# A change to a kernel

A Trainium2 kernel in raw Bass. Each change is traced through the code before it is run; then its result is given, and at the end why.

## The kernel

This version passes the check below. Parts that the changes do not touch are left out, as marked.

~~~python
import numpy as np
import concourse.bass as bass
from concourse import mybir
from contextlib import ExitStack
F32 = mybir.dt.float32
BF16 = mybir.dt.bfloat16
I32 = mybir.dt.int32
ALU = mybir.AluOpType
ACT = mybir.ActivationFunctionType
AX = mybir.AxisListType
P = 128
D = 128
# ... lines 13 to 18 left out
QUAD = 4
RING = 4
DEEP = 8
UNROLL = 8
BEHIND = 3
PIECE = 7
EARLY = 2
GROUP = 16
# ... lines 27 to 53 left out
        whole = -(-edges // P) + 1
# ... lines 55 to 58 left out
def wait(eng, sem, value):
    if isinstance(value, int) and value <= 0:
        return
    eng.wait_ge(sem, value)
def build(nc, sz, a):
    NB, NS, T = sz.blocks, sz.slots, sz.tiles
    NQ, PARTS = sz.quads, sz.parts
    LIVE = sz.live
    ctx = ExitStack()
    with ctx:
        def sb(name, shape, dt=F32):
            return ctx.enter_context(nc.sbuf_tensor(name, shape, dt))
        def sem(name):
            return ctx.enter_context(nc.semaphore(name))
        def dram(name, shape, dt=F32):
            return nc.dram_tensor(name, shape, dt, kind="Internal").ap()
        tab2 = dram("tab2", (NS * P, 2 * D))
        tab1 = dram("tab1", (NS * P, D))
# ... lines 77 to 80 left out
        reld = dram("reld", (T, P), BF16)
# ... lines 82 to 84 left out
        X = sb("X", [P, NS, D])
        H = sb("H", [P, NS, D])
# ... lines 87 to 93 left out
        SCR = sb("SCR", [P, 3072])
        S = sb("S", [P, RING, QUAD, P])
        ST = sb("ST", [P, 2, QUAD, P])
# ... lines 97 to 101 left out
        ident = sb("ident", [P, P])
        iota = sb("iota", [P, P])
        MASK = sb("MASK", [P, NS, TYPES])
# ... lines 105 to 138 left out
        SRCM = MV[:, :, :, :].rearrange("p r j d -> p (r j d)")[:, 0:T]
        DSTM = MV[:, :, :, :].rearrange("p r j d -> p (r j d)")[:, T:T + sz.cols * (P + 1)].rearrange("p (c e) -> p c e", c=sz.cols)
        SRCALL = SRCM.bitcast(I32)
        RELALL = MV[:, :, :, :].rearrange("p r j d -> p (r j d)")[:, T:2 * T]
# ... lines 143 to 148 stand in the diff
        QD = [PB[1 + r][:, :].rearrange("p (j d) -> p j d", j=QUAD) for r in range(2)]
        HOP = PB[3][:, 3 * P:4 * P]
        ENDS = PB[3][0:1, 2 * P:4 * P]
        CARRIES = PB[3][:, 3 * P:3 * P + 2]
        BREAKS = PSA[:, :, :, :].rearrange("p r j d -> p (r j d)")[0:1, 0:PARTS * P]
        IOTAP = PB[0][:, 0:P]
        GATEP = PB[3][:, :].rearrange("p (j d) -> p j d", j=QUAD)
        dve_done = sem("dve_done")
        consts = sem("consts")
        def edge_sems(n):
# ... lines 159 to 165 stand in the diff
        reg_note = "computed on the chip from the tile's position, always in range"
        def at(i, u, d, ring=RING):
            v = u + d
            i = i + v // UNROLL if v // UNROLL else i
            v %= UNROLL
            return i * UNROLL + v, v % ring, i * (UNROLL // ring) + v // ring, v
        def valid(q):
            return not isinstance(q, int) or 0 <= q < NQ
        def live(q):
            return not isinstance(q, int) or 0 <= q < LIVE
# ... lines 176 to 179 left out
        def gathered_by(q, slot, turn):
            if not isinstance(q, int):
                return (turn + 1) * QUAD * 16
            return 16 * sum(position(k) < LIVE * QUAD for n in range(slot, q + 1, RING) for k in range(n * QUAD, n * QUAD + QUAD))
# ... lines 184 to 189 left out
        LAG = sz.part_iters + 1
# ... lines 191 to 221 left out
        TURNS_ALL = sz.turns
        per_iter = UNROLL // QUAD
        WTURNS_ALL, WLIVE = sz.whole_turns, sz.whole_live
# ... lines 225 to 232 left out
        def whole_turn(i, u, d):
            return turn_at(i, u, d, WTURNS_ALL)
# ... lines 235 to 358 left out
        def cut(n, dt=F32):
# ... lines 360 to 362 left out
        ON_ACT = (NS, NS * 3 // 5, NS * 21 // 50)
# ... lines 364 to 395 left out
        order, step_b, when, due, seen = (cut(NE) for _ in range(5))
# ... lines 397 to 514 left out
        def dve_proj(dve, n, plan=None):
            s = proj[n]
            dve.sem_inc(s["inputs"], 1)
            def copy(dst, src):
                return nc.vector.tensor_scalar(dst, src, 1.0, None, ALU.mult)
            def step(b, r):
# ... lines 521 to 536 left out
                if has_block(m) and n == 1:
                    dve.wait_ge(s["evacuated"], m + 1)
                    nc.vector.bn_stats(STATS[:, bass.ds(m, 1), :].rearrange("p o k -> p (o k)"),
                                       QT[:, bass.ds(m, 1), :].rearrange("p o d -> p (o d)")).then_inc(stats_taken, 1)
# ... lines 541 to 543 left out
                if has_block(m):
                    dve.wait_ge(s["multiplied"], m + 1)
                    ps = PB[2 + rm]
# ... lines 547 to 557 left out
                    copy(STG[:, rm, :], ps[:, 0:2 * D]).then_inc(s["evacuated"], 1)
            pairs(dve, step, 2 if n == 0 else 4, PLAN_LEAD if n == 0 else 2)
            dve.wait_ge(s["evacuated"], NS)
        def sp_tiles(sp, k):
# ... lines 562 to 564 left out
            rows = slice(k * GROUP, (k + 1) * GROUP)
            sp.dma_start(flagd.rearrange("t (c k) e -> k t c e", k=ROWS_OF)[k], STARTS[rows, :, :]).then_inc(tiles_stored, 16)
            sp.dma_start(reld.rearrange("(c h t g) e -> h g t c e", h=PER_COL, t=GROUP, g=sz.chunk)[k // sz.chunk, k % sz.chunk],
                         RELB[rows, :, :]).then_inc(tiles_stored, 16)
        def sp_proj(sp, n):
            s = proj[n]
            def step(b, r):
# ... lines 572 to 576 left out
                if isinstance(b, int) and b == PLAN_LOADED:
                    sp.wait_ge(tiles_stored, STORES)
                    sp.dma_start(BROW[:, :], metad[0:1, :]).then_inc(rows_in, 16)
                sp.wait_ge(s["evacuated"], b + 1)
                sp.dma_start(tab2[bass.ds(b * P, P), :], STG[:, r, :]).then_inc(s["stored"][r], 16)
# ... lines 582 to 587 stand in the diff
        mv_loaded = [sem(f"mv_loaded{r}") for r in range(RING)]
# ... lines 589 to 595 stand in the diff
        mixed_out = sem("mixed_out")
        settled = {k: sem(k + "_gated") for k in ("dve_step", "spread_out", "rows_normed")}
        rows_stored = sem("rows_stored")
        sage = {k: sem(k + "_sage") for k in ("mean_put", "own_put", "sage_turned", "sage_copied", "sage_multiplied", "dve_step", "spread_out",
                                              "rows_normed", "gelu_out", "rows_final")}
        may_go = sem("may_go")
        MIX_STEPS = 4
        GATE_STEPS, GATE_USED, GATE_SPREAD, GATE_FACTORS = 9, 4, 7, 9
        SAGE_STEPS, SAGE_BIASED, SAGE_SPREAD, SAGE_FACTORS, SAGE_SCALED = 7, 1, 3, 5, 7
        rows_read = {0: scored["multiplied"], 2: ps[2]["agg_done"], 3: gated["multiplied"], 4: ps[4]["agg_done"]}
        PROD = SCR[:, 0:1024].rearrange("p (r j d) -> p r j d", r=2, j=QUAD)
        ABUF = SCR[:, 1024:1280].rearrange("p (r c) -> p r c", r=2)
        WMW = D + HEADS + 1
        WM = SCR[:, 1280:1280 + 2 * QUAD * WMW].rearrange("p (r j d) -> p r j d", r=2, j=QUAD)
        AE = SCR[:, 2400:2656].rearrange("p (r c) -> p r c", r=2)
        ATS = SCR[:, 2656:2912].rearrange("p (r e) -> p r e", r=2)
        LOH = SCR[:, 0:2048].bitcast(BF16).rearrange("p (r j c) -> p r j c", r=2 * RING, j=QUAD)
        HIH = SCR[:, 2048:2048 + RING * QUAD * NS].bitcast(BF16).rearrange("p (r j c) -> p r j c", r=2 * RING, j=QUAD)
        HN = SCR[:, 0:2 * D].rearrange("p (r d) -> p r d", r=2)
        HNT = SCR[:, 2 * D:4 * D].rearrange("p (r d) -> p r d", r=2)
        MIXED = SCR[:, 4 * D:8 * D].rearrange("p (r d) -> p r d", r=2)
        HC = LIVE * QUAD
        LO = FLG[:, 0:HC // 2].bitcast(BF16)
# ... lines 619 to 626 stand in the diff
        YB = SCR[:, 8 * D:10 * D].rearrange("p (r d) -> p r d", r=2)
        eps_col, minus_p = small[:, 14:15], small[:, 15:16]
        TS = MASK[:, :, :].rearrange("p b t -> p (b t)")[:, 0:32].rearrange("p (r k) -> p r k", r=2)
        ATP = PB[3][:, 0:P]
        AEP = PB[3][:, P:2 * P]
        HISTP = PB[2][:, 0:NS]
        def registers(eng, row, q, most):
            _, values = nc.values_load_multi_w_load_instructions(
                row[0:1, bass.ds(q * QUAD, QUAD)], engines=[eng.engine], min_val=0, max_val=most,
                skip_runtime_bounds_check_because=reg_note)
            return values
        def turn_block(eng, t, row=0):
            return nc.values_load(TURNS[0:1, bass.ds(row * P + t, 1)], engines=[eng.engine], min_val=0, max_val=NB if row == 0 else NB - 2,
                                  skip_runtime_bounds_check_because=reg_note)
        def whole_block(eng, t, row=0):
            return nc.values_load(WTURNS[0:1, bass.ds(row * (P // 2) + t, 1)], engines=[eng.engine], min_val=0,
                                  max_val=NB if row == 0 else NB - 2, skip_runtime_bounds_check_because=reg_note)
# ... lines 644 to 646 left out
        def line_of(tab, b):
            return tab[:, bass.ds(b, 1), :].rearrange("p o d -> p (o d)")
        def in_order(k):
            m, k = divmod(k, GROUP * sz.chunk)
            t, g = divmod(k, sz.chunk)
# ... lines 652 to 657 stand in the diff
        def pool_gathers(pool, n, rows, table):
            s = ps[n]
            ring = len(s["gathered"])
            for q in range(NQ if n == 0 else LIVE):
                slot, turn = q % ring, q // ring
                if n == 0 and all(position(k) >= LIVE * QUAD for k in range(q * QUAD, q * QUAD + QUAD)):
                    continue
                if turn:
                    pool.wait_ge(rows_read[n], q - ring + 1)
                    if n == 0:
                        pool.wait_ge(mv_stored[slot], turn * 16)
                    pool.sem_inc(may_go, 1)
                for j in range(QUAD):
                    k = q * QUAD + j if n == 0 else in_order(q * QUAD + j)
# ... lines 672 to 678 stand in the diff
        def _(pool):
            nc.gpsimd.memset(ident[:, :], 0.0).then_inc(consts, 1)
            pool.wait_ge(consts, 1)
            nc.gpsimd.affine_select(out=ident[:, :], in_=ident[:, :], compare_op=ALU.not_equal, fill=1.0,
# ... lines 683 to 688 left out
            nc.gpsimd.indirect_dma_start(
                out=DSTI, out_offset=None, in_=a["dst_pm"],
                in_offset=bass.IndirectOffsetOnAxis(ap=row_i[:, 0:1], axis=0)).then_inc(dst_loaded, 16)
            pool.wait_ge(planned, WINDOWS_KNOWN)
            pool.sem_inc(may_go, 1)
            for c in range(NC):
                for src, dst in ((a["src_win"], SRCW), (a["dst_win"], DSTW)):
                    nc.gpsimd.indirect_dma_start(
                        out=dst[:, c, :], out_offset=None, in_=src,
# ... lines 698 to 703 left out
                    nc.gpsimd.dma_start(flags[h:P - HEADS:HEADS, :, sz.span:sz.span + 1], starts[1:GROUP, :, 0:1]).then_inc(flags_in, 16)
                run = sz.chunk * GROUP
                if PARTS > 1:
                    nc.gpsimd.dma_start(LASTK[0:1, 1:PARTS], metad[2:3, run - 1:(PARTS - 1) * run:run]).then_inc(flags_in, 16)
# ... lines 708 to 714 stand in the diff
            nc.gpsimd.tensor_copy(REL[:, :], SCR[:, 0:T]).then_inc(reordered, 1)
            pool.wait_ge(planned, LAID_OUT)
            for c_ in range(NC):
                for src, dst in ((a["src_win"], SRCALL[:, c_ * P:(c_ + 1) * P]), (a["dst_win"], DSTM[:, c_, :].bitcast(I32))):
                    nc.gpsimd.indirect_dma_start(
# ... lines 720 to 728 stand in the diff
                slot = q % DEEP
                if q >= DEEP:
                    pool.wait_ge(ps[4]["agg_done"], q - DEEP + 1)
                    pool.sem_inc(may_go, 1)
                for j in range(QUAD):
                    k = q * QUAD + j
                    nc.gpsimd.indirect_dma_start(
                        out=whole_rows(q, j), out_offset=None, in_=tab1,
                        in_offset=bass.IndirectOffsetOnAxis(ap=SRCALL[:, k:k + 1], axis=0),
                    ).then_inc(ps[4]["gathered"][slot], 16)
        def sp_mixed(sp):
            def store(t, r):
                sp.wait_ge(mixed["staged"], t + 1)
                sp.sem_inc(may_go, 1)
                wait(sp, mixed_out, t * 16)
                sp.sem_inc(may_go, 1)
                b = turn_block(sp, t)
                sp.dma_start(tab2[bass.ds(b * P, P), :], MIXED[:, r, :]).then_inc(mixed_out, 16)
            for r in range(2):
                store(r, r)
            for t in range(2, TURNS_ALL // 2 * 2):
                store(t, t % 2)
            if TURNS_ALL % 2:
                store(TURNS_ALL - 1, 0)
        def sp_edge_rows(sp):
            def step(i, u):
                q, slot, turn, v = at(i, u, 0)
# ... lines 756 to 765 stand in the diff
                    sp.wait_ge(ps[3]["agg_done"], LIVE)
                    sp.sem_inc(may_go, 1)
                    sp.dma_start(BROWW, wholed).then_inc(rows_in, 16)
                due_now = turn_at(i, u, 10)
                if due_now:
# ... lines 771 to 779 stand in the diff
                wait(sp, out_stored, t * 16)
# ... lines 781 to 787 stand in the diff
            def row(q, slot):
                wait(sp, scored["st_made"], q - RING + 1)
                sp.sem_inc(may_go, 1)
                sp.dma_start(RELROW0[:, slot, :], relt.rearrange("(q r) e -> q (r e)", r=QUAD)[bass.ds(q, 1), :]
                             .to_broadcast([P, QUAD * P])).then_inc(row_loaded[slot], 16)
            def step(i, u, scores, messages):
                q, slot, _, _ = at(i, u, EARLY)
                if scores and valid(q):
                    row(q, slot)
                q, slot, turn, _ = at(i - LAG, u, 0)
                if messages and valid(q):
                    sp.wait_ge(mv_stored[slot], (turn + 1) * 16)
                    sp.sem_inc(may_go, 1)
                    wait(sp, weighted["weighted"], q - RING + 1)
                    sp.sem_inc(may_go, 1)
                    sp.dma_start(MV[:, slot, :, :].rearrange("p j d -> p (j d)"),
                                 mvd[bass.ds(q, 1), :, :].rearrange("o p f -> (o p) f")).then_inc(mv_loaded[slot], 16)
                q, slot, turn, _ = at(i, u, 0)
                if scores and valid(q):
                    sp.wait_ge(s["gathered"][slot], gathered_by(q, slot, turn))
                    sp.sem_inc(may_go, 1)
                    sp.dma_start(mvd[bass.ds(q, 1), :, :].rearrange("o p (j d) -> (o p) j d", j=QUAD),
                                 G2[:, slot, :, D:2 * D]).then_inc(mv_stored[slot], 16)
            def step_and_store(i, u, scores, messages):
                step(i, u, scores, messages)
                if i * UNROLL + u == LATE_FROM + WHOLE_STORED_AT:
                    sp.wait_ge(planned, LAID_OUT)
                    sp.sem_inc(may_go, 1)
# ... lines 816 to 824 left out
        def _(sp):
# ... lines 826 to 836 left out
            with nc.allow_non_contiguous_dma(reason="columns of a few words"):
                for dst, src in loads:
                    sp.dma_start(dst, src).then_inc(w_loaded, 16)
                sp.dma_start(X[:, :, :], a["x"].rearrange("(b p) d -> p b d", p=P)).then_inc(x_loaded, 16)
# ... lines 841 to 848 left out
            sp.wait_ge(ps[1]["rows_added"], T)
# ... lines 850 to 857 left out
            table, half_act = tab1.rearrange("(b p) d -> p b d", p=P), ON_ACT[2] // 2
            for some in (slice(0, half_act), slice(ON_ACT[2], NS), slice(half_act, ON_ACT[2])):
# ... lines 860 to 863 left out
                sp.dma_start(table[:, some, :], H[:, some, :]).then_inc(table_out, 16)
# ... lines 865 to 876 left out
            sp.wait_ge(mixed_out, 16 * TURNS_ALL)
# ... lines 878 to 885 left out
            sp.dma_start(a["out"][last * P:sz.nodes, :], X[0:sz.nodes - last * P, last, :]).then_inc(out_stored, 16)
            sp.wait_ge(out_stored, 16 * (WTURNS_ALL + 1))
        def pe_agg(pe, n, q, slot, par, rhs, width, banks=None, depth=2):
            s = ps[n]
# ... lines 890 to 894 left out
        def pe_sage(pe, i, u):
            now = whole_turn(i, u, 2)
            if now:
                t, r = now
                pe.wait_ge(sage["mean_put"], t + 1)
# ... lines 900 to 906 stand in the diff
            if now:
                t, r = now
                pe.wait_ge(sage["sage_copied"], t + 1)
                nc.tensor.matmul(SAGEP[r], TURNED[:, r, 0, :], W[:, 0:D], start=True, stop=False)
                nc.tensor.matmul(SAGEP[r], TURNED[:, r, 1, :], W[:, D:2 * D], start=False, stop=True
                                 ).then_inc(sage["sage_multiplied"], 1)
        def pe_mean(pe):
            def step(i, u):
                q, slot, turn, v = at(i, u, 0)
                pe_sage(pe, i, u)
                if q < WLIVE:
                    _, deep, round_, _ = at(i, u, 0, DEEP)
                    pe.wait_ge(ps[4]["gathered"][deep], (round_ + 1) * 64)
# ... lines 920 to 930 left out
        def pe_degree(pe):
            s, t_ = ps[2], mixed
            def step(i, u, hist):
                q, slot, turn, v = at(i, u, 0)
                now = early_turn(i, u, 3, hist)
                if now:
# ... lines 937 to 939 left out
                    nc.tensor.transpose(PB[1][:, r * P:(r + 1) * P], HN[:, r, :], ident[:, :]).then_inc(t_["turned"], 1)
                now = early_turn(i, u, 4, hist)
                if now:
# ... lines 943 to 945 left out
                    own = PB[2 + r][:, 3 * D:4 * D]
                    nc.tensor.matmul(PB[2 + r][:, :], HNT[:, r, :], W[:, 0:4 * D], start=True, stop=False, skip_group_check=True)
                    nc.tensor.matmul(own, ident[:, :], HN[:, r, :], start=False, stop=False, skip_group_check=True)
                    nc.tensor.matmul(own, ident[:, :], ROWS[:, 0, :], start=False, stop=True, skip_group_check=True
                                     ).then_inc(t_["multiplied"], 1)
# ... lines 951 to 972 left out
                _, deep, round_, _ = at(i, u, 0, DEEP)
                pe.wait_ge(s["gathered"][deep], (round_ + 1) * 64)
# ... lines 975 to 977 left out
        def _(pe):
# ... lines 979 to 1009 left out
            def step(i, u, scores, messages):
                q, slot, turn, v = at(i, u, -1)
                if scores and valid(q):
                    pe.wait_ge(s["st_made"], q + 1)
                    wait(pe, s["multiplied"], q - 1)
# ... lines 1015 to 1019 left out
                q, slot, turn, v = at(i, u, -3)
                if scores and valid(q) and v % 4 == 3:
# ... lines 1022 to 1026 left out
                    nc.tensor.transpose(ATP, ABUF[:, (v // 4) % 2, :], ident[:, :]).then_inc(s["grp_turned"], 1)
                q, slot, turn, v = at(i - LAG, u, 0)
                if isinstance(i, int) and i in hooks[1:] and u == 4:
                    pe.wait_ge(rescaled, hooks.index(i))
                if messages and valid(q) and v % 4 == 0:
# ... lines 1032 to 1038 left out
                    nc.tensor.transpose(AEP, ATS[:, (v // 4) % 2, :], ident[:, :]).then_inc(w["grp_turned"], 1)
                q, slot, turn, v = at(i - LAG, u, -3)
# ... lines 1041 to 1053 left out
            pe.wait_ge(mixed["settled"], TURNS_ALL)
            pe.wait_ge(rows_in, 16 * (1 + PARTS))
            s = gated
            def step(i, u):
                q, slot, turn, v = at(i, u, 0)
                if live(q):
                    blocks = registers(pe, BROW, q, NB)
                    pe.wait_ge(ea_loaded[slot], (turn + 1) * 64)
                    wait(pe, s["gate_done"], 2 * (q - 1))
                    for j in range(QUAD):
                        nc.tensor.matmul(QD[v % 2][:, j, :], EA[:, slot, j, :], W[:, 4 * D:5 * D], start=j == 0, stop=False,
                                         skip_group_check=True)
                    pe.wait_ge(s["st_made"], q + 1)
                    for j in range(QUAD):
# ... lines 1068 to 1075 stand in the diff
                    pe.wait_ge(s["multiplied"], q + 1)
                    pe_agg(pe, 3, q, slot, v % 2, lambda j: RHS[:, v % 2, j, :], 2 * D)
            steps(pe, step, 1)
            pe.wait_ge(w_next, 16 * 12)
            pe.wait_ge(turns_in, 32)
            pe_mean(pe)
        @block.scalar
        def _(act):
# ... lines 1084 to 1089 left out
            def normalise(src, dst, func):
# ... lines 1091 to 1093 left out
                for b in range(ON_ACT[turn_no[0] - 1]):
                    nc.scalar.activation(dst[:, b, :], src[:, b, :], func, bias=st1[:, b:b + 1],
                                         scale=st2[:, b:b + 1]).then_inc(normed, 1)
            def turn_root(s, i, u, d, every, nth, turns=TURNS_ALL):
                now = turn_at(i, u, d, turns)
                if now:
                    t, r = now
                    act.wait_ge(s["dve_step"], t * every + nth)
                    nc.scalar.activation(TS[:, r, 8:9], TS[:, r, 7:8], ACT.Sqrt, bias=eps_col).then_inc(s["spread_out"], 1)
            def act_degree(act):
                t_ = mixed
                def step(i, u, hist):
                    now = early_turn(i, u, 5, hist)
                    if now:
                        t, r = now
                        act.wait_ge(t_["multiplied"], t + 1)
                        act.sem_inc(may_go, 1)
                        if not isinstance(t, int) or t >= 2:
                            act.wait_ge(mixed_out, (t - 1) * 16)
                            act.sem_inc(may_go, 1)
                        nc.scalar.copy(line_of(QT, turn_block(act, t)), PB[2 + r][:, 2 * D:3 * D])
                        nc.scalar.copy(MIXED[:, r, :], PB[2 + r][:, 0:2 * D]).then_inc(t_["staged"], 1)
                    now = early_turn(i, u, 3, hist)
                    if now:
                        t, r = now
                        act.wait_ge(t_["turned"], t + 1)
                        wait(act, t_["multiplied"], t - 1)
                        nc.scalar.copy(HNT[:, r, :], PB[1][:, r * P:(r + 1) * P]).then_inc(t_["copied"], 1)
                    now = early_turn(i, u, 2, hist)
                    if now:
                        t, r = now
                        act.wait_ge(t_["factors"], t * 2 + 2)
                        act.sem_inc(may_go, 1)
                        if not isinstance(t, int) or t >= 2:
                            act.wait_ge(t_["multiplied"], t - 1)
                            act.sem_inc(may_go, 1)
                        nc.scalar.activation(HN[:, r, :], line_of(X, turn_block(act, t)), ACT.Relu, bias=TS[:, r, 9:10],
                                             scale=TS[:, r, 8:9]).then_inc(t_["rows_normed"], 1)
                    now = early_turn(i, u, 0, hist)
                    if now:
                        t, r = now
                        act.wait_ge(t_["dve_step"], t * MIX_STEPS + MIX_STEPS)
                        nc.scalar.activation(TS[:, r, 8:9], TS[:, r, 7:8], ACT.Sqrt, bias=eps_col).then_inc(t_["spread_out"], 1)
# ... lines 1137 to 1142 left out
            for k in range(2):
                nc.scalar.copy(W3[:, :, k * D:(k + 1) * D], PB[1 + k][:, 0:3 * D].rearrange("p (t d) -> p t d", t=3)).then_inc(w_made, 1)
# ... lines 1145 to 1147 left out
            def norm_row(b):
                line = lambda tab: tab[:, bass.ds(b, 1), 0:D].rearrange("p o d -> p (o d)")
                nc.scalar.activation(line(H), line(X), ACT.Relu, bias=st1[:, bass.ds(b, 1)],
                                     scale=st2[:, bass.ds(b, 1)]).then_inc(normed, 1)
# ... lines 1152 to 1164 left out
            def step(i, u, scores, messages):
                q, slot, turn, v = at(i - LAG, u, -1)
                if messages and valid(q) and v % 4 == 0:
                    act.wait_ge(w["grp_turned"], group_of(i - LAG, u, -1) + 1)
                    wait(act, w["weighted"], q - QUAD)
                    nc.scalar.copy(AE[:, (v // 4) % 2, :], AEP).then_inc(w["grp_copied"], 1)
                q, slot, turn, v = at(i - LAG, u, -2)
                if messages and valid(q):
                    wait(act, ps[1]["agg_done"], q - 1)
# ... lines 1174 to 1177 left out
                q, slot, turn, v = at(i, u, 0)
                if scores and valid(q):
                    act.wait_ge(row_loaded[slot], (turn + 1) * 16)
                    far = RELROW0[:, slot, :]
                    nc.scalar.activation(far, far, ACT.Square, bias=minus_p).then_inc(s["far_known"], 1)
                    wait(act, s["q_spread"], q - 1)
                    act.wait_ge(s["far_known"], q + 1)
                    nc.scalar.activation(ST[:, v % 2, :, :].rearrange("p j e -> p (j e)"), far, ACT.Relu, bias=1.0, scale=-1.0
                                         ).then_inc(s["st_made"], 1)
                q, slot, turn, v = at(i, u, -3)
                if scores and valid(q) and v % 4 == 3:
                    g = group_of(i, u, -3)
                    act.wait_ge(s["grp_turned"], g + 1)
                    nc.scalar.copy(ring_group(g), ATP).then_inc(s["grp_copied"], 1)
                q, slot, turn, v = at(i - LAG, u, 0)
                if messages and valid(q) and v % 4 == 0:
                    g = group_of(i - LAG, u, 0)
                    wait(act, w["grp_turned"], g - 1)
                    nc.scalar.copy(ATS[:, (v // 4) % 2, :], ring_group(g)).then_inc(w["grp_staged"], 1)
            layer0_steps(act, step, exponentials)
            root(ALPHA2)
            act_proj(act, 1)
            normalise(QT, QT, ACT.Identity)
            normalise(X, H, ACT.Relu)
            act.wait_ge(turns_in, 32)
# ... lines 1203 to 1213 stand in the diff
                if live(q):
                    act.wait_ge(s["pre_done"], q + 1)
                    wait(act, ps[3]["agg_done"], q - 1)
                    nc.scalar.activation(RHS[:, v % 2, :, D:2 * D], QD[v % 2], ACT.Sigmoid).then_inc(s["gate_done"], 1)
                    wait(act, s["multiplied"], q)
# ... lines 1219 to 1235 stand in the diff
            act.wait_ge(settled["rows_normed"], TURNS_ALL)
            s = sage
            act.wait_ge(turns_in, 32)
            def step(i, u):
                now = whole_turn(i, u, 2)
                if now:
                    t, r = now
                    act.wait_ge(s["sage_turned"], t + 1)
                    wait(act, s["sage_multiplied"], t - 1)
                    nc.scalar.copy(TURNED[:, r, :, :].rearrange("p k d -> p (k d)"), PB[1][:, 0:2 * P]).then_inc(s["sage_copied"], 1)
                turn_root(s, i, u, 4, SAGE_STEPS, SAGE_SPREAD, WTURNS_ALL)
                now = whole_turn(i, u, 5)
                if now:
                    t, r = now
                    act.wait_ge(s["dve_step"], t * SAGE_STEPS + SAGE_FACTORS)
                    nc.scalar.activation(YB[:, r, :], YB[:, r, :], ACT.Identity, bias=TS[:, r, 9:10],
                                         scale=TS[:, r, 8:9]).then_inc(s["rows_normed"], 1)
                now = whole_turn(i, u, 6)
                if now:
# ... lines 1255 to 1266 stand in the diff
                q, slot, turn, v = at(i, u, 0)
                n = shared_at(q, SHARED_ADD)
                if n is not None:
                    row = line_of(acc3, shared(dve, 0, n))
                    dve.wait_ge(shared_done, n + 1)
                    dve.wait_ge(ps[4]["rows_added"], (q - BEHIND) * QUAD)
                    wait(dve, shared_added, n)
                    nc.vector.tensor_tensor(row, row, SHAREDP[n % 2], ALU.add).then_inc(shared_added, 1)
                qa, aslot, _, _ = at(i, u, -BEHIND)
# ... lines 1276 to 1293 left out
            dve.wait_ge(ps[4]["rows_added"], WLIVE * QUAD)
        def degree(dve, c_, onehot, row_adder, stats, factors, out_known):
            t_ = mixed
            def step(i, u, hist):
                q, slot, turn, v = at(i, u, -BEHIND)
                add = row_adder(2, acc3, D, q, slot, banks=PSQ)
                q, slot, turn, v = at(i, u, 0)
# ... lines 1301 to 1363 left out
        def _(dve):
# ... lines 1365 to 1375 left out
            def row_adder(n, acc, width, q, par, on=True, banks=PSA):
# ... lines 1377 to 1380 left out
                def add(j):
                    rows = acc[:, bass.ds(blocks[j], 1), :].rearrange("p o d -> p (o d)")
# ... lines 1383 to 1795 left out
            def step(i, u, scores, messages):
                q, slot, turn, v = at(i - LAG, u, -4)
# ... lines 1798 to 1804 left out
                q, slot, turn, v = at(i, u, -2)
# ... lines 1806 to 1810 left out
                    v_.tensor_tensor(PROD[:, v % 2, :, :], G2[:, slot, :, 0:D], QD[v % 2], ALU.mult).then_inc(s["multiplied"], 1)
# ... lines 1812 to 1842 left out
            dve.wait_ge(ps[1]["rows_added"], T)
# ... lines 1844 to 1886 left out
            def mix_stats(s, t, r):
                b = turn_block(dve, t)
                both, x_row = line_of(acc2, b), line_of(X, b)
                c_ = TurnChain(s, t * MIX_STEPS)
                c_(v_.scalar_tensor_tensor(x_row, both[:, 0:D], OUTDEG[:, bass.ds(b, 1)], x_row, ALU.mult, ALU.add))
                dve.sem_inc(may_go, 1)
                c_(v_.tensor_scalar(both, both, 0.0, None, ALU.mult))
                dve.sem_inc(may_go, 1)
                turn_stats(c_, mixed, x_row, r)
            degree(dve, c, onehot, row_adder, mix_stats, mix_factors, out_known)
            s, s_ = gated, settled
            def chain(t, done):
                return TurnChain(s_["dve_step"], t * GATE_STEPS + done)
            def step(i, u):
                q, slot, turn, v = at(i, u, 0)
                if live(q):
                    onehot(3, q, slot)
# ... lines 1904 to 1910 stand in the diff
                    add(j)
                now = turn_at(i, u, 4)
                if now:
                    t, r = now
                    turn_factors(chain(t, GATE_SPREAD), s_, t, r)
                    dve.sem_inc(may_go, 1)
                now = turn_at(i, u, 0)
                if now:
                    t, r = now
                    both = line_of(acc2, turn_block(dve, t))
                    c_ = chain(t, 0)
                    wait(dve, ps[3]["rows_added"], tiles_by(t, 0))
                    c_(v_.tensor_scalar(both[:, D:2 * D], both[:, D:2 * D], 1e-6, None, ALU.max))
                    dve.sem_inc(may_go, 1)
                    c_(v_.reciprocal(both[:, D:2 * D], both[:, D:2 * D]))
                now = turn_at(i, u, 1)
                if now:
# ... lines 1928 to 1932 left out
                    wait(dve, ps[3]["rows_added"], tiles_by(t, QUAD))
# ... lines 1934 to 1936 left out
                if now:
# ... lines 1938 to 1941 left out
                    wait(dve, ps[3]["rows_added"], tiles_by(t, 2 * QUAD))
                    c_(v_.tensor_scalar(used, used, 0.0, None, ALU.mult))
                    dve.sem_inc(may_go, 1)
                    turn_stats(c_, s_, line_of(X, b), r)
            steps(dve, step, after(4))
            dve.wait_ge(ps[3]["rows_added"], LIVE * QUAD)
            s_ = sage
            def sage_rows(i, u):
                now = whole_turn(i, u, 7)
                if now:
# ... lines 1952 to 1955 left out
                    v_.tensor_tensor(line_of(X, b), line_of(X, b), YB[:, r, :], ALU.add).then_inc(s_["rows_final"], 1)
# ... lines 1957 to 1969 left out
                if now:
                    t, r = now
                    c_ = TurnChain(s_["dve_step"], t * SAGE_STEPS)
                    dve.wait_ge(s_["sage_multiplied"], t + 1)
# ... lines 1974 to 1977 left out
                if now:
                    t, r = now
                    wait(dve, s_["sage_turned"], t - 1)
                    wait(dve, ps[4]["rows_added"], whole_by(t))
# ... lines 1982 to 1989 left out
def kernel(x, src, dst, edge_attr_128, node_type_3, **w):
# ... lines 1991 to 1995 left out
    rows = sz.slots * P
# ... lines 1997 to 2001 left out
    def windows(v, value, before=0):
# ... lines 2003 to 2034 left out
~~~

## The check

Each version is built for the chip and then run in the instruction-level simulator with its race detector on. The run must end, and the outputs must be finite and agree with the reference within bounds. A version can fail by a data race, a semaphore race, a deadlock, NaN or inf, wrong values, a read of memory that it has not written, or a refusal by the build. The simulator fills memory that was never written with NaN and refuses most reads of bytes that still belong to an earlier tile.

## Change 1, to the kernel above

~~~diff
--- before.py
+++ after.py
@@ -143,6 +143,10 @@
         RHS = FLG[:, 0:2 * QUAD * 2 * D].rearrange("p (r j d) -> p r j d", r=2, j=QUAD)
         G2 = G[:, :].rearrange("p (r j d) -> p r j d", r=RING, j=QUAD)
         G1 = G[:, :].rearrange("p (r j d) -> p r j d", r=DEEP, j=QUAD)
+        HF = H[:, :, :].rearrange("p b d -> p (b d)")
+        half_ring = RING * QUAD * 2 * D
+        G2FAR = HF[:, 0:half_ring].rearrange("p (r j d) -> p r j d", r=RING, j=QUAD)
+        STAGED = HF[:, half_ring:half_ring + 2 * D].rearrange("p (r d) -> p r d", r=2)
         PSA = ctx.enter_context(nc.psum_tensor("PSA", [P, 2, QUAD, 2 * D], F32))
         PB = [ctx.enter_context(nc.psum_tensor(f"PB{i}", [P, 512], F32)) for i in range(4)]
         PSQ = PSA[:, :, :, :].rearrange("p r j d -> p (r j d)").rearrange("p (r j d) -> p r j d", r=BEHIND + 1, j=QUAD)
@@ -159,7 +163,7 @@
             s = {"onehot_ready": sem(f"onehot_ready_{n}")} if n != "scores" else {}
             if n != "scores":
                 s |= {k: sem(f"{k}_{n}") for k in ("agg_done", "rows_added")}
-            if n != "messages":
+            if n not in ("messages", "gated"):
                 s["gathered"] = [sem(f"gathered{r}_{n}") for r in range(DEEP if n in ("degree", "mean") else RING)]
             return s
         block = ctx.enter_context(nc.Block())
@@ -582,6 +586,9 @@
             pairs(sp, step, 0, PLAN_LEAD)
         names = ("scores", "messages", "degree", "gated", "mean")
         ps = [edge_sems(n) for n in names]
+        ps[3]["gathered"] = ps[2]["gathered"]
+        GATHERED_BEFORE = [len(range(r, LIVE, DEEP)) for r in range(DEEP)]
+        ROWS_BEFORE = NQ // RING
         scored = {k: sem(k + "_scores") for k in ("far_known", "st_made", "q_spread", "multiplied", "reduced", "grp_turned", "grp_copied")}
         row_loaded = [sem(f"row_loaded{r}_scores") for r in range(RING)]
         mv_stored = [sem(f"mv_stored{r}") for r in range(RING)]
@@ -589,7 +596,6 @@
         weighted = {k: sem(k + "_messages") for k in ("grp_staged", "grp_turned", "grp_copied", "prob_put", "weighted")}
         hist_ready = sem("hist_ready")
         gated = {k: sem(k + "_gated") for k in ("far_known", "st_made", "pre_done", "gate_done", "multiplied")}
-        rel_loaded = [sem(f"rel_loaded{r}") for r in range(2)]
         ea_loaded = [sem(f"ea_loaded{r}") for r in range(RING)]
         mixed = {k: sem(k + "_degree") for k in ("dve_step", "factors", "spread_out", "rows_normed", "turned", "copied", "multiplied", "staged",
                                                  "settled")}
@@ -619,8 +625,7 @@
         HI = FLG[:, HC // 2:HC].bitcast(BF16)
         SRCPM = FLG[:, HC:2 * HC].bitcast(I32)
         SRCTMP = FLG[:, 2 * HC:3 * HC].bitcast(I32)
-        RELROW = SCR[:, 0:512].bitcast(BF16).rearrange("p (r e) -> p r e", r=2)
-        FAR = SCR[:, 512:1024]
+        RELROW = SCR[:, 0:1024].bitcast(BF16).rearrange("p (r e) -> p r e", r=RING)
         EA = SCR[:, 1024:3072].rearrange("p (r j e) -> p r j e", r=RING, j=QUAD)
         MEANS = SCR[:, 0:4 * D].rearrange("p (r k d) -> p r k d", r=2, k=2)
         TURNED = SCR[:, 4 * D:8 * D].rearrange("p (r k d) -> p r k d", r=2, k=2)
@@ -652,6 +657,8 @@
             return m * GROUP * sz.chunk + g * GROUP + t
         def ordered(v):
             return v.rearrange("o (m g t) -> o m t g", m=PARTS, t=GROUP)
+        def gated_rows(slot):
+            return G2[:, slot, :, :] if slot < RING else G2FAR[:, slot - RING, :, :]
         def whole_rows(q, j):
             k = q * QUAD + j
             return QT[:, k, :] if k < NB else G1[:, q % DEEP, j, :]
@@ -672,7 +679,7 @@
                     if n == 0 and position(k) >= LIVE * QUAD:
                         continue
                     nc.gpsimd.indirect_dma_start(
-                        out=rows[:, slot, j, :], out_offset=None, in_=table,
+                        out=rows(slot)[:, j, :], out_offset=None, in_=table,
                         in_offset=bass.IndirectOffsetOnAxis(ap=SRC[:, k:k + 1], axis=0),
                     ).then_inc(s["gathered"][slot], 16)
         @block.gpsimd
@@ -708,7 +715,7 @@
             nc.gpsimd.memset(ACCR[:, 0:LATE], 0.0).then_inc(acc_cleared, 1)
             for r in range(2):
                 pool.wait_ge(proj[0]["stored"][r], 16 * NS // 2)
-            pool_gathers(pool, 0, G2, tab2)
+            pool_gathers(pool, 0, lambda slot: G2[:, slot, :, :], tab2)
             pool.wait_ge(ps[1]["rows_added"], T)
             nc.gpsimd.tensor_copy(SCR[:, 0:T].rearrange("p (m t g) -> p m t g", m=PARTS, t=GROUP), ordered(REL[:, :])).then_inc(reordered, 1)
             pool.wait_ge(reordered, 1)
@@ -720,9 +727,9 @@
                         out=dst, out_offset=None, in_=src,
                         in_offset=bass.IndirectOffsetOnAxis(ap=wIw[:, c_:c_ + 1], axis=0)).then_inc(windows_in, 16)
             pool.wait_ge(table_out, 48)
-            pool_gathers(pool, 2, G1, tab1)
+            pool_gathers(pool, 2, lambda slot: G1[:, slot, :, :], tab1)
             pool.wait_ge(mixed_out, 16 * TURNS_ALL)
-            pool_gathers(pool, 3, G2, tab2)
+            pool_gathers(pool, 3, gated_rows, tab2)
             pool.wait_ge(rows_stored, 16 * TURNS_ALL)
             pool.wait_ge(planned, WINDOWS_CAST + len(SOME))
             for q in range(WLIVE):
@@ -756,10 +763,10 @@
                 if live(q):
                     wait(sp, gated["pre_done"], q - RING + 1)
                     sp.sem_inc(may_go, 1)
-                    wait(sp, gated["far_known"], q - 1)
+                    wait(sp, gated["st_made"], q - RING + 1)
                     sp.sem_inc(may_go, 1)
-                    sp.dma_start(RELROW[:, v % 2, :], reld.rearrange("(q r) e -> q (r e)", r=QUAD)[bass.ds(q, 1), :]
-                                 .to_broadcast([P, QUAD * P])).then_inc(rel_loaded[v % 2], 16)
+                    sp.dma_start(RELROW[:, slot, :], reld.rearrange("(q r) e -> q (r e)", r=QUAD)[bass.ds(q, 1), :]
+                                 .to_broadcast([P, QUAD * P])).then_inc(row_loaded[slot], 16)
                     for j, first in enumerate(registers(sp, SROW, q, sz.edge_end)):
                         sp.dma_start(EA[:, slot, j, :], a["ea_t"][:, bass.ds(first, P)]).then_inc(ea_loaded[slot], 16)
                 if q == LIVE + 6:
@@ -771,9 +778,14 @@
                     t, r = due_now
                     sp.wait_ge(settled["rows_normed"], t + 1)
                     b = turn_block(sp, t)
-                    sp.dma_start(tab1[bass.ds(b * P, P), :], line_of(H, b)).then_inc(rows_stored, 16)
+                    sp.dma_start(tab1[bass.ds(b * P, P), :], STAGED[:, r, :]).then_inc(rows_stored, 16)
             steps(sp, step, after(10))
         def sp_results(sp):
+            def own(t):
+                wait(sp, sage["sage_turned"], t - 1)
+                sp.sem_inc(may_go, 1)
+                b = whole_block(sp, t)
+                sp.dma_start(MEANS[:, t % 2, 1, :], tab1[bass.ds(b * P, P), :]).then_inc(sage["own_put"], 16)
             def store(t):
                 sp.wait_ge(sage["rows_final"], t + 1)
                 sp.sem_inc(may_go, 1)
@@ -781,7 +793,12 @@
                 sp.sem_inc(may_go, 1)
                 b = whole_block(sp, t, 1)
                 sp.dma_start(a["out"][bass.ds(b * P, P), :], line_of(X, b)).then_inc(out_stored, 16)
+            sp.wait_ge(rows_stored, 16 * TURNS_ALL)
+            for t in range(2):
+                own(t)
             for t in range(WTURNS_ALL):
+                if t + 2 < WTURNS_ALL:
+                    own(t + 2)
                 store(t)
         def sp_layer0(sp):
             s = ps[0]
@@ -900,7 +917,7 @@
                 wait(pe, sage["sage_copied"], t)
                 if t:
                     pe.wait_ge(sage["dve_step"], (t - 1) * SAGE_STEPS + SAGE_BIASED)
-                pe.wait_ge(sage["own_put"], t + 1)
+                pe.wait_ge(sage["own_put"], (t + 1) * 16)
                 nc.tensor.transpose(PB[1][:, 0:P], MEANS[:, r, 0, :], ident[:, :])
                 nc.tensor.transpose(PB[1][:, P:2 * P], MEANS[:, r, 1, :], ident[:, :]).then_inc(sage["sage_turned"], 1)
             now = whole_turn(i, u, 3)
@@ -1068,8 +1085,9 @@
                         nc.tensor.matmul(QD[v % 2][:, j, :], ST[:, v % 2, j, :],
                                          QT[:, bass.ds(blocks[j], 1), :].rearrange("p o d -> p (o d)"), start=False, stop=False,
                                          skip_group_check=True)
-                    pe.wait_ge(ps[3]["gathered"][slot], (turn + 1) * 64)
-                    nc.tensor.matmul(QD[v % 2], ident[:, :], G2[:, slot, :, 0:D], start=False, stop=True,
+                    _, deep, round_, _ = at(i, u, 0, DEEP)
+                    pe.wait_ge(ps[3]["gathered"][deep], (GATHERED_BEFORE[deep] + round_ + 1) * 64)
+                    nc.tensor.matmul(QD[v % 2], ident[:, :], gated_rows(deep)[:, :, 0:D], start=False, stop=True,
                                      skip_group_check=True).then_inc(s["pre_done"], 1)
                 q, slot, turn, v = at(i, u, -1)
                 if live(q):
@@ -1203,11 +1221,12 @@
             act_degree(act)
             s = gated
             def spread_rows(q, turn, v):
-                act.wait_ge(rel_loaded[v % 2], (turn + 1) * 16)
-                nc.scalar.activation(FAR, RELROW[:, v % 2, :], ACT.Square, bias=minus_p).then_inc(s["far_known"], 1)
+                act.wait_ge(row_loaded[q % RING], (ROWS_BEFORE + turn + 1) * 16)
+                far = RELROW[:, q % RING, :]
+                nc.scalar.activation(far, far, ACT.Square, bias=minus_p).then_inc(s["far_known"], 1)
                 wait(act, s["pre_done"], q - 1)
                 act.wait_ge(s["far_known"], q + 1)
-                nc.scalar.activation(ST[:, v % 2, :, :].rearrange("p j e -> p (j e)"), FAR, ACT.Relu, bias=1.0, scale=-1.0
+                nc.scalar.activation(ST[:, v % 2, :, :].rearrange("p j e -> p (j e)"), far, ACT.Relu, bias=1.0, scale=-1.0
                                      ).then_inc(s["st_made"], 1)
             def step(i, u):
                 q, slot, turn, v = at(i, u, -1)
@@ -1219,17 +1238,16 @@
                     nc.scalar.activation(GATEP, QD[v % 2], ACT.Sigmoid).then_inc(s["gate_done"], 1)
                 q, slot, turn, v = at(i, u, 1)
                 if live(q):
-                    wait(act, s["st_made"], q)
-                    spread_rows(q, at(i, u, 1, 2)[2], v)
+                    spread_rows(q, turn, v)
                 turn_root(settled, i, u, 3, GATE_STEPS, GATE_SPREAD)
                 now = turn_at(i, u, 4)
                 if now:
                     t, r = now
                     act.wait_ge(settled["dve_step"], t * GATE_STEPS + GATE_FACTORS)
-                    wait(act, rows_stored, t * 16)
+                    wait(act, rows_stored, (t - 1) * 16)
                     act.sem_inc(may_go, 1)
                     b = turn_block(act, t)
-                    nc.scalar.activation(line_of(H, b), line_of(X, b), ACT.Relu, bias=TS[:, r, 9:10],
+                    nc.scalar.activation(STAGED[:, r, :], line_of(X, b), ACT.Relu, bias=TS[:, r, 9:10],
                                          scale=TS[:, r, 8:9]).then_inc(settled["rows_normed"], 1)
             spread_rows(0, 0, 0)
             steps(act, step, after(4))
@@ -1255,12 +1273,6 @@
                     t, r = now
                     act.wait_ge(s["dve_step"], t * SAGE_STEPS + SAGE_SCALED)
                     nc.scalar.activation(YB[:, r, :], YB[:, r, :], ACT.Gelu).then_inc(s["gelu_out"], 1)
-                now = whole_turn(i, u, 1)
-                if now:
-                    t, r = now
-                    wait(act, s["sage_turned"], t - 1)
-                    act.sem_inc(may_go, 1)
-                    nc.scalar.copy(MEANS[:, r, 1, :], line_of(H, whole_block(act, t))).then_inc(s["own_put"], 1)
             steps(act, step, whole_after(6), sz.whole_iters)
         def mean(dve, onehot, row_adder, more):
             def step(i, u):
@@ -1904,7 +1916,7 @@
                 q, slot, turn, v = at(i, u, -1)
                 if live(q):
                     dve.wait_ge(s["gate_done"], 2 * q + 2)
-                    v_.tensor_tensor(RHS[:, v % 2, :, 0:D], G2[:, slot, :, D:2 * D], GATEP, ALU.mult).then_inc(s["multiplied"], 1)
+                    v_.tensor_tensor(RHS[:, v % 2, :, 0:D], gated_rows(q % DEEP)[:, :, D:2 * D], GATEP, ALU.mult).then_inc(s["multiplied"], 1)
                 q, slot, turn, v = at(i, u, -2)
                 add = row_adder(3, acc2, 2 * D, q, v % 2)
                 for j in range(QUAD):
~~~

### Trace

1. The hunks, in order.
- Views: `G2FAR` = H columns 0 to 4095, `STAGED` = the next 256 columns.
- `edge_sems`: no own `gathered` for "gated".
- `ps[3]["gathered"]` aliases `ps[2]["gathered"]` (8 semaphores), with `GATHERED_BEFORE` and `ROWS_BEFORE` as offsets.
- `rel_loaded` goes; `row_loaded` is reused.
- `RELROW` becomes 4 slots in SCR 0:1024 and `FAR` goes.
- `gated_rows` added; `pool_gathers` takes a function, at three call sites.
- `sp_edge_rows`: row load by `slot`, waiting on `st_made`; the store to `tab1` reads `STAGED[:, r, :]`.
- `sp_results`: new `own(t)` DMA from `tab1` to `MEANS[:, t % 2, 1, :]`, incrementing `own_put` by 16.
- PE: `own_put` threshold times 16; gated waits at depth 8.
- ACT: in-place far, `rows_stored` wait one turn looser, output to `STAGED`; the copy into `MEANS` removed.
- DVE: product reads `gated_rows(q % DEEP)`.

2. Does the H view have room? half_ring = 4*4*256 = 4096, plus 256 gives 4352 columns, which needs NS of at least 34. NS is not printed, so this cannot be settled and is not charged.

3. Is H still being read when gathers land in it? The printed store `sp.dma_start(table[:, some, :], H[:, some, :])` counts on `table_out`; Pool waits `table_out, 48` before the degree gathers and `mixed_out, 16 * TURNS_ALL` before the gated ones. The degree lines printed normalise from X, and the ACT and SP readers of H in the later phases are exactly those the diff removes. Whether a left-out alias reads H is not shown.

4. Do the aliased gather counts agree? In degree, slot r gets 64 for each q = r, r+8, ... below LIVE, so `GATHERED_BEFORE[r]` rounds. Gated q=0 on slot 0 waits (before+1)*64, q=8 (before+2)*64. Gated gathers start after `mixed_out` is complete, and within a slot q=8 first waits `rows_read[3], 1`, i.e. `multiplied` of q=0, after both reads of slot 0. PE reads columns 0:D before `pre_done`; DVE reads D:2D at `multiplied`. One batch is in flight per slot, and every wait asks for all of it. That closes.

5. Does `row_loaded` start from the assumed value? Layer 0 loads a row for every q below NQ. The printed `ordered` view has T = PARTS*16*chunk, so NQ = 4*PARTS*chunk, divisible by RING, and every slot holds NQ/4 times 16. Gated q=0 then waits (ROWS_BEFORE+1)*16, q=4 one round more. The reload of slot 0 for q=4 waits `st_made` 1, which follows the in-place Square and the Relu read of that slot. The removed `st_made` wait protected the single FAR; each q now has its own slot, and ST is still guarded by `pre_done`. RELROW 0:1024 ends where EA starts.

6. `row_loaded[q % RING]` and `gated_rows(q % DEEP)` need q to be a Python integer. `steps` is left out, but the neighbouring `if q == LIVE + 6` and `if q < WLIVE` in the same style of steps suggest integers there. No fault is shown.

7. Is `STAGED` safe between ACT and SP? ACT runs t=0 and t=1 without waiting, since (t-1)*16 is at most 0. SP issues store 0 after `rows_normed` 1 and store 1 after `rows_normed` 2, with no wait on `rows_stored` between them. At t=2 ACT waits `rows_stored` at least 16 before overwriting slot 0. Formerly ACT waited t*16 before each row, so store t could only be issued once store t-1 had landed. Now stores 0 and 1 can be in flight together on one semaphore. The Trainium skill's DMA page states that engines finish independently and that with two in-flight DMAs on one semaphore the wait for the earlier can pass on increments of the later. So the wait for 16 can be met by a mix, and slot 0 may be overwritten while still being read. `sp_mixed`, with the same two-slot shape, has SP itself do `wait(sp, mixed_out, t * 16)` before each store; here nothing does.

8. The same question for `own_put`. SP waits `rows_stored` complete, then calls own(0) and own(1). Their waits are `sage_turned` at -1 and 0, which return at once. Two DMAs, into MEANS slots 0 and 1, both add 16 to `own_put`. PE for t=0 waits `own_put` at least 16, then transposes `MEANS[:, 0, 1, :]`. Eight from own(0) and eight from own(1) satisfy it with slot 0 partly unwritten. own(2) waits `sage_turned` 1, while own(1) may still be open, so pairs recur throughout. Is there an order from the SP queue? The same page says completion is not FIFO per issuing engine. Nothing closes this.

9. Remaining places. MEANS overlaps RELROW columns, but own(0) follows all `rows_stored`, hence every `rows_normed`, which ACT issues after its spreads. own(t+2) before store(t) waits only on `sage_turned` t+1, for which own(0) to own(t+1) are already issued, so no cycle appears. `tab1` is read after its stores are complete.

10. Weighing: the data paths, offsets and ring counts hold on the printed lines. Two semaphores, `rows_stored` and `own_put`, take increments from two unordered DMAs while a wait asks for an intermediate value. Which waits are ambiguous follows from the issue structure, with `rows_stored` met first, at ACT's third turn, and `own_put` later. A data race would be the consequence of the ambiguous wait, so the forecast is a semaphore race.

Verdict before the run: it fails with a semaphore race (chance of passing: 12 in 100).

### Result

The version failed with a data race.

~~~text
RaceCondition: Single-core race (core 0)
WRITE(tab1) without proper synchronization with prior op WRITE(tab1) that updates rows_stored to 16, but this WRITE only waited on rows_stored >= 0. Both are SDMA packets (numbered per (queue, engine) ring, over the whole run, in the order their producers registered them): prior is packets on HWDGE queue of SP (qSPDynamicHW) engines 0,1,2,3,4,5,6,7,8,9,10,11,12,13,14,15 (#922 on engine 0); current is packets on HWDGE queue of SP (qSPDynamicHW) engines 0,1,2,3,4,5,6,7,8,9,10,11,12,13,14,15 (#943 on engine 0): same ring (engine 0), but no packet from #922 up to (not including) #943 carries DMB o [cut]
Prior Instruction I-16261 :  SP DMACopy out=[dt.float32@tab1_set:R[SP_tmp_16259][[128, 128], [1, 128]], R64[SP_bcreg1_lo:SP_bcreg1_hi]] in=[dt.float32@H_set+4096:[[6400, 128], [1, 128]], R64[SP_bcreg1_lo:SP_bcreg1_hi]] queue=qSPDynamicHW mode=Copy oob_is_err=True cce_op=AluOpType.bypass single_packet=False ant_dge_precooked=True  update:S[rows_stored]+=16
Current Instruction I-16376 :  SP DMACopy out=[dt.float32@tab1_set:R[SP_tmp_16374][[128, 128], [1, 128]], R64[SP_bcreg1_lo:SP_bcreg1_hi]] in=[dt.float32@H_set+4224:[[6400, 128], [1, 128]], R64[SP_bcreg1_lo:SP_bcreg1_hi]] queue=qSPDynamicHW mode=Copy oob_is_err=True cce_op=AluOpType.bypass single_packet=False ant_dge_precooked=True  update:S[rows_stored]+=16
~~~

## Trying a fix

Step 7 found the missing SP wait: the relaxed ACT wait lets I-16376 store to `tab1` with `rows_stored >= 0` while I-16261, raising it to 16, is open. The register-addressed writes themselves race. SP must wait `t * 16`; step 8's `own_put` needs the same. The message is cut.

~~~diff
--- before.py
+++ after.py
@@ -778,4 +778,7 @@
                     t, r = due_now
                     sp.wait_ge(settled["rows_normed"], t + 1)
+                    sp.sem_inc(may_go, 1)
+                    wait(sp, rows_stored, t * 16)
+                    sp.sem_inc(may_go, 1)
                     b = turn_block(sp, t)
                     sp.dma_start(tab1[bass.ds(b * P, P), :], STAGED[:, r, :]).then_inc(rows_stored, 16)
@@ -784,4 +787,6 @@
             def own(t):
                 wait(sp, sage["sage_turned"], t - 1)
+                sp.sem_inc(may_go, 1)
+                wait(sp, sage["own_put"], t * 16)
                 sp.sem_inc(may_go, 1)
                 b = whole_block(sp, t)
~~~

Each `tab1` store now follows the full count of the earlier ones, so ACT's `(t - 1) * 16` is unambiguous too. Each `own` load likewise follows the increments that PE counts for the earlier turn. Both new waits concern DMAs already issued, so no cycle arises. The remaining risk is a fault hidden later, likely in the aliased SCR views or in SP's early use of `WTURNS`, whose load is left out. Passing is more likely than not. Chance of passing: 77 in 100.

The patched version passed the check.

The pass confirms that the two SP waits together satisfy the check; neither was run alone, so the `own_put` wait is not proven necessary, and the patched version was not run on a chip. The fault is cured. ACT can still fill one `STAGED` slot while the other is being stored; two stores, or two `own` loads, no longer overlap. The forecast's worry about `WTURNS` rested on a left-out load and did not show.

## Why change 1 failed

The deciding rule is the DMA page's: one queue does not order a DMA's write after an earlier DMA's write, so where both may touch the same bytes the later needs a wait on the earlier. ACT's former `wait(act, rows_stored, t * 16)` gave it through `rows_normed`.

The block numbers in `TURNS` are not printed, so whether the reported pair alone would harm a chip is not shown. At t=2 the loosened wait could: mixed increments can satisfy 16 while `STAGED` slot 0 is still being read (not run).

The trace in hindsight. Step 7 had the cause, "Now stores 0 and 1 can be in flight together", but followed only the semaphore and the source `STAGED`. It did not ask whether the two destinations need an order. The store's `tab1[bass.ds(b * P, P), :]`, with b read by `turn_block`, shows destinations at register-held offsets, which may touch the same bytes. `wait(sp, mixed_out, t * 16)` and `wait(sp, out_stored, t * 16)` guard stores of that same form.

Step 10 then erred in calling a data race "the consequence of the ambiguous wait". The write pair stands at turn 1, before ACT's first nonzero wait at turn 2.

Step 2's open question closes with the message: a row of 6400 words gives NS = 50, so 4352 columns fit.

Step 8's `own_put` suspicion is sound, though no run showed it by itself: the increments of own(1) came after neither PE's first wait nor the increments of own(0). In the patched version own(t) first waits for `t * 16`, which supplies the second of those orders.

To carry over. When a wait on a store's semaphore is loosened to double-buffer the source, check also whether it ordered successive stores that may touch the same bytes, as at register-held offsets. Check too whether two DMAs now share a semaphore in flight while a wait counts only the earlier.
